# A change to a kernel

A Trainium2 kernel in Tile. Each change is traced through the code before it is run; then its result is given, and at the end why.

## The inputs

The reference program's inputs, by name, type and shape:

~~~text
L0_attn_x: float32 [2, 1024, 512]
L0_attn_Wq: float32 [512, 512]
L0_attn_bq: float32 [512]
L0_attn_Wk: float32 [128, 512]
L0_attn_bk: float32 [128]
L0_attn_Wv: float32 [128, 512]
L0_attn_bv: float32 [128]
L0_attn_Wo: float32 [512, 512]
L0_attn_bo: float32 [512]
L0_ffn_gate_w: float32 [1408, 512]
L0_ffn_up_w: float32 [1408, 512]
L0_ffn_down_w: float32 [512, 1408]
L0_ffn_gate_s: float32 [1408]
L0_ffn_up_s: float32 [1408]
L0_ffn_down_s: float32 [512]
~~~

## The kernel

This version passes the check below.

~~~python
import math
import concourse.bass as bass
import concourse.tile as tile
from concourse import mybir
from concourse.masks import make_identity
F32 = mybir.dt.float32
AF = mybir.ActivationFunctionType
ALU = mybir.AluOpType
AX = mybir.AxisListType
PSUM = bass.MemoryType.PSUM
P = 128
B, T, D = 2, 1024, 512
HQ, HKV, HD = 32, 8, 16
G = HQ // HKV
E = 32
INTER = 1408
NT = T // P
NC = D // P
NF = INTER // P
W = D + 2 * HKV * HD
QK = D + HKV * HD
KV = D + HKV * HD
HALF = 512
NH = T // HALF
TH = HALF // P
SCALE = 1.0 / math.sqrt(HD)
EPS = 1e-5
TB = 512
NB = B * T // TB
TBT = TB // P
def attn_ffn_kernel(tc, x, wqkv, bqkv, wo, bo, rope, wg, wu, wd, gs, us, ds, out):
    nc = tc.nc
    def pool(name, bufs=1, **kw):
        return tc.alloc_tile_pool(name=name, bufs=bufs, **kw)
    base = pool("base")
    ident = base.tile([P, P], F32, name="ident")
    make_identity(nc, ident)
    epst = base.tile([P, 1], F32, name="epst")
    nc.vector.memset(epst, EPS)
    xr = []
    for b in range(B):
        xr_b = base.tile([P, NT, D], F32, name=f"xr{b}")
        xr.append(xr_b)
    dsb = base.tile([P, D], F32, name="dsb")
    gst = base.tile([P, NF], F32, name="gst")
    ust = base.tile([P, NF], F32, name="ust")
    ap1 = pool("ap1")
    ap2 = pool("ap2", 2)
    ap3 = pool("ap3", 3)
    qp1 = pool("qp1", side="right")
    qp2 = pool("qp2", 2, side="right")
    ps_a = pool("ps_a", 3, space=PSUM)
    ps_b = pool("ps_b", 3, space=PSUM)
    ps_v = pool("ps_v", 1, space=PSUM)
    ps_t = pool("ps_t", 1, space=PSUM)
    def load_x(b, t0, t1):
        nc.sync.dma_start(
            out=xr[b][:, t0:t1, :],
            in_=x[b, t0 * P : t1 * P, :].rearrange("(t p) d -> p t d", p=P),
        )
    wqkv_sb = qp1.tile([P, NC, W], F32, name="wqkv_sb")
    bqkv_sb = qp1.tile([P, W], F32, name="bqkv_sb")
    rope_sb = qp1.tile([P, NT, 2, HD], F32, name="rope_sb")
    rows = [qp1.tile([P, NT, W], F32, name=f"rows{b}") for b in range(B)]
    wo_sb = ap1.tile([P, NC, D], F32, name="wo_sb")
    bo_sb = ap1.tile([P, D], F32, name="bo_sb")
    load_x(0, 0, 1)
    for c in range(NC):
        nc.sync.dma_start(out=wqkv_sb[:, c, :], in_=wqkv[:, c, :])
    nc.sync.dma_start(out=bqkv_sb, in_=bqkv.to_broadcast([P, W]))
    nc.sync.dma_start(out=rope_sb, in_=rope)
    load_x(0, 1, 4)
    load_x(0, 4, 8)
    load_x(1, 0, 4)
    load_x(1, 4, 8)
    nc.sync.dma_start(out=wo_sb, in_=wo)
    nc.sync.dma_start(out=bo_sb, in_=bo.to_broadcast([P, D]))
    nc.sync.dma_start(out=dsb, in_=ds.to_broadcast([P, D]))
    nc.sync.dma_start(out=gst, in_=gs)
    nc.sync.dma_start(out=ust, in_=us)
    ka = ap1.tile([P, NT, G, E], F32, name="ka")
    nc.gpsimd.memset(ka, 1.0)
    qas, vas = [], []
    for i in range(2):
        qa = ap1.tile([P, NT, G, E], F32, name=f"qa{i}")
        nc.gpsimd.memset(qa, 0.0)
        qas.append(qa)
    for i in range(3):
        va = ap1.tile([P, NT, E], F32, name=f"va{i}")
        nc.gpsimd.memset(va, 1.0)
        vas.append(va)
    def transposed(src, dst):
        pt = ps_t.tile([P, 4, P], F32, tag="pt", name="pt")
        for c in range(4):
            nc.tensor.transpose(pt[:, c, :], src(c), ident)
        nc.scalar.copy(dst, pt)
    XT, AT = {}, {}
    def qkv_turn(b, t):
        XT[b, t] = qp2.tile([P, NC, P], F32, tag="xT", name="xT")
        transposed(lambda c: xr[b][:, t, c * P : (c + 1) * P], XT[b, t])
    def qkv(b, t):
        xT = XT.pop((b, t))
        raw = qp2.tile([P, W], F32, tag="raw", name="raw")
        for n0, n1 in ((0, D), (D, W)):
            pq = ps_a.tile([P, HALF], F32, tag="pa", name="pq")
            for c in range(NC):
                nc.tensor.matmul(
                    pq[:, 0 : n1 - n0],
                    xT[:, c, :],
                    wqkv_sb[:, c, n0:n1],
                    start=c == 0,
                    stop=c == NC - 1,
                )
            nc.vector.tensor_tensor(raw[:, n0:n1], pq[:, 0 : n1 - n0], bqkv_sb[:, n0:n1], ALU.add)
        nh = HQ + HKV
        heads = raw[:, 0:QK].rearrange("p (h d) -> p h d", d=HD)
        r1 = qp1.tile([P, nh, HD], F32, tag="r1", name="r1")
        r2 = qp1.tile([P, nh, HD], F32, tag="r2", name="r2")
        h2 = HD // 2
        nc.gpsimd.tensor_tensor(
            r1, heads, rope_sb[:, t, 0:1, :].to_broadcast([P, nh, HD]), ALU.mult
        )
        for to, fr in ((0, h2), (h2, 0)):
            nc.gpsimd.tensor_tensor(
                r2[:, :, to : to + h2],
                heads[:, :, fr : fr + h2],
                rope_sb[:, t, 1:2, to : to + h2].to_broadcast([P, nh, h2]),
                ALU.mult,
            )
        nc.gpsimd.tensor_tensor(
            rows[b][:, t, 0:QK],
            r1.rearrange("p h d -> p (h d)"),
            r2.rearrange("p h d -> p (h d)"),
            ALU.add,
        )
        nc.gpsimd.tensor_copy(rows[b][:, t, KV:W], raw[:, KV:W])
    units = [(b, g) for b in range(B) for g in range(HKV)]
    KT, QT, QBT, MX = {}, {}, {}, {}
    def prep_copies(u):
        b, g = units[u]
        nc.gpsimd.tensor_copy(
            ka[:, :, :, 0:HD],
            rows[b][:, :, D + g * HD : D + (g + 1) * HD].unsqueeze(2).to_broadcast([P, NT, G, HD]),
        )
        nc.gpsimd.tensor_copy(
            qas[u % 2][:, :, :, 0:HD],
            rows[b][:, :, g * G * HD : (g + 1) * G * HD].rearrange("p t (j d) -> p t j d", d=HD),
        )
        nc.gpsimd.tensor_copy(
            vas[u % 3][:, :, 0:HD], rows[b][:, :, KV + g * HD : KV + (g + 1) * HD]
        )
        KT[u] = ap3.tile([P, T], F32, tag="KT", name=f"KT{u}")
        QT[u] = ap2.tile([P, T], F32, tag="QT", name=f"QT{u}")
    def turned(rows_of, to, half):
        transposed(
            lambda c: rows_of[:, half * TH + c, :, :].rearrange("p j e -> p (j e)"),
            to[:, half * HALF : (half + 1) * HALF].rearrange("p (c n) -> p c n", n=P),
        )
    def max_pair(u, s, heads):
        t, half = divmod(s, NH)
        if u not in MX:
            MX[u] = ap2.tile([P, NT, G, NH], F32, tag="mx", name=f"mx{u}")
        made = []
        for j in heads:
            pa = ps_a.tile([P, HALF], F32, tag="pa", name="pa")
            nc.tensor.matmul(
                pa,
                QT[u][j * E : j * E + HD, t * P : (t + 1) * P],
                KT[u][j * E : j * E + HD, half * HALF : (half + 1) * HALF],
                start=True,
                stop=True,
            )
            made.append((j, pa))
        for j, pa in made:
            nc.vector.tensor_reduce(MX[u][:, t, j, half : half + 1], pa, AX.X, ALU.max)
    def max_rows(u, half):
        if half == 0:
            QBT[u] = ap2.tile([P, T], F32, tag="QBT", name=f"QBT{u}")
        ts = slice(half * TH, (half + 1) * TH)
        nc.vector.tensor_reduce(
            qas[u % 2][:, ts, :, HD], MX[u][:, ts, :, :], AX.X, ALU.max, negate=True
        )
    def exp_pair(u, s, heads, prob):
        qh, kc = divmod(s, NT)
        made = []
        for j in heads:
            pb = ps_b.tile([P, HALF], F32, tag="pb", name="pb")
            r = slice(j * E, j * E + HD + 1)
            nc.tensor.matmul(
                pb,
                KT[u][r, kc * P : (kc + 1) * P],
                QBT[u][r, qh * HALF : (qh + 1) * HALF],
                start=True,
                stop=True,
            )
            made.append((j, pb))
        for j, pb in made:
            nc.scalar.activation(prob[:, j, :], pb, AF.Exp, scale=SCALE)
    PV = {}
    def av(u, s, prob):
        qh, kc = divmod(s, NT)
        if kc == 0:
            PV[u, qh] = ps_v.tile([P, HALF], F32, tag="pv", name="pv")
        for j in range(G):
            nc.tensor.matmul(
                PV[u, qh][j * E : (j + 1) * E, :],
                vas[u % 3][:, kc, :],
                prob[:, j, :],
                start=kc == 0,
                stop=kc == NT - 1,
            )
        if kc == NT - 1:
            o = ap2.tile([P, HALF], F32, tag="o", name="o")
            nc.vector.tensor_copy(o, PV.pop((u, qh)))
            PV["o"] = (u, qh, o)
    ATT = {}
    def normalise():
        u, qh, o = PV.pop("o")
        b, g = units[u]
        if b not in ATT:
            ATT[b] = ap1.tile([P, NT, D], F32, tag="att", name=f"att{b}")
        pt = ps_t.tile([P, TH, P], F32, tag="pt", name="pt")
        for c in range(TH):
            nc.tensor.transpose(pt[:, c, :], o[:, c * P : (c + 1) * P], ident)
        pt = pt.rearrange("p c (j e) -> p c j e", e=E)
        rec = ap2.tile([P, TH, G], F32, tag="rec", name="rec")
        nc.vector.reciprocal(rec, pt[:, :, :, HD])
        nc.vector.tensor_tensor(
            ATT[b][:, qh * TH : (qh + 1) * TH, g * G * HD : (g + 1) * G * HD].rearrange(
                "p c (j d) -> p c j d", d=HD
            ),
            pt[:, :, :, 0:HD],
            rec.unsqueeze(3).to_broadcast([P, TH, G, HD]),
            ALU.mult,
        )
    def stats(mv_t, row, p):
        st = p.tile([P, 6], F32, tag="st", name="st")
        nc.vector.bn_stats(st, row)
        nc.vector.bn_aggr(mv_t, st)
    def rstd(mv, p, n):
        sd = p.tile([P, n], F32, tag="sd", name="sd")
        nc.scalar.activation(sd, mv[:, :, 1], AF.Sqrt, bias=epst)
        rs = p.tile([P, n], F32, tag="rs", name="rs")
        nc.vector.reciprocal(rs, sd)
        return rs
    MV = {}
    def residual_bias(b):
        nc.gpsimd.tensor_tensor(
            xr[b], xr[b], bo_sb.unsqueeze(1).to_broadcast([P, NT, D]), ALU.add
        )
    def project_turn(b, t):
        AT[b, t] = ap2.tile([P, NC, P], F32, tag="attT", name="attT")
        transposed(lambda c: ATT[b][:, t, c * P : (c + 1) * P], AT[b, t])
    def project(b, t):
        if b not in MV:
            MV[b] = ap2.tile([P, NT, 2], F32, tag="mv", name=f"mv{b}")
        attT = AT.pop((b, t))
        py = ps_a.tile([P, D], F32, tag="pa", name="py")
        for c in range(NC):
            nc.tensor.matmul(py, attT[:, c, :], wo_sb[:, c, :], start=c == 0, stop=c == NC - 1)
        nc.vector.tensor_tensor(xr[b][:, t, :], py, xr[b][:, t, :], ALU.add)
        stats(MV[b][:, t, :], xr[b][:, t, :], ap2)
    def norm1(b):
        rs = rstd(MV[b], ap2, NT)
        for t in range(NT):
            nc.vector.tensor_scalar(
                xr[b][:, t, :],
                xr[b][:, t, :],
                MV[b][:, t, 0:1],
                rs[:, t : t + 1],
                ALU.subtract,
                ALU.mult,
            )
    n_units = len(units)
    n_steps = NH * NT
    beside = {}
    def at(u, s, *calls):
        n = u * n_steps + s
        beside.setdefault(n, []).extend(calls)
    for u in range(n_units):
        if u:
            at(u, 0, lambda u=u: max_rows(u, 1))
            at(u, 1, normalise)
            at(u, 2, lambda u=u: turned(qas[u % 2], QBT[u], 1))
        at(u, 10, normalise)
        if u + 1 < n_units:
            at(u, NT, lambda u=u: max_rows(u + 1, 0))
            at(u, NT + 3, lambda u=u: turned(qas[(u + 1) % 2], QBT[u + 1], 0))
        if u + 2 < n_units:
            at(u, NT + 2, lambda u=u: prep_copies(u + 2))
            for half in range(NH):
                at(u, NT + 4 + 2 * half, lambda u=u, half=half: turned(ka, KT[u + 2], half))
                at(
                    u,
                    NT + 5 + 2 * half,
                    lambda u=u, half=half: turned(qas[u % 2], QT[u + 2], half),
                )
    for b in range(1, B):
        for t in range(NT):
            u, s = (b - 1) * HKV + 2 + t // 2, (3, 6)[t % 2]
            at(u, s, lambda b=b, t=t: qkv_turn(b, t))
            at(u, s + 1, lambda b=b, t=t: qkv(b, t))
        at((b - 1) * HKV + 6, 3, lambda b=b: residual_bias(b))
        for t in range(NT):
            at(b * HKV, t + 1, lambda b=b, t=t: project_turn(b - 1, t))
            at(b * HKV, t + 2, lambda b=b, t=t: project(b - 1, t))
        at(b * HKV, NT + 3, lambda b=b: norm1(b - 1))
    order = tc.manual_schedule()
    order.__enter__()
    qkv_turn(0, 0)
    for t in range(NT):
        if t + 1 < NT:
            qkv_turn(0, t + 1)
        qkv(0, t)
    residual_bias(0)
    for u in (0, 1):
        prep_copies(u)
        for half in range(NH):
            turned(ka, KT[u], half)
            turned(qas[u], QT[u], half)
        if u == 0:
            for s in range(n_steps):
                for heads in ((0, 1), (2, 3)):
                    max_pair(0, s, heads)
            for half in range(NH):
                max_rows(0, half)
                turned(qas[0], QBT[0], half)
    fp = wg_sb = wu_sb = None
    late = None
    for u in range(n_units):
        for s in range(n_steps):
            prob = ap2.tile([P, G, HALF], F32, tag="prob", name="prob")
            for i in range(2):
                exp_pair(u, s, (2 * i, 2 * i + 1), prob)
                if u + 1 < n_units:
                    max_pair(u + 1, s, (2 - 2 * i, 3 - 2 * i))
            if late is not None:
                av(*late)
            late = (u, s, prob)
            for f in beside.get(u * n_steps + s, ()):
                f()
        if u == n_units - 3:
            qp2.release()
            qp1.release()
            fp = pool("fp", side="right")
            wg_sb = fp.tile([P, NC, INTER], F32, name="wg_sb")
            wu_sb = fp.tile([P, NC, INTER], F32, name="wu_sb")
            for c in range(NC):
                nc.sync.dma_start(out=wg_sb[:, c, :], in_=wg[:, c, :])
                nc.sync.dma_start(out=wu_sb[:, c, :], in_=wu[:, c, :])
    av(*late)
    normalise()
    project_turn(B - 1, 0)
    for t in range(NT):
        if t + 1 < NT:
            project_turn(B - 1, t + 1)
        project(B - 1, t)
    norm1(B - 1)
    order.__exit__(None, None, None)
    for p in (ps_t, ps_v, ps_b, ps_a, ap3, ap2, ap1):
        p.release()
    fp1 = pool("fp1")
    fp2 = pool("fp2", 2)
    ps_g = pool("ps_g", 2, space=PSUM)
    ps_u = pool("ps_u", 2, space=PSUM)
    ps_d = pool("ps_d", 2, space=PSUM)
    ps_x = pool("ps_x", 2, space=PSUM)
    wd_sb = fp1.tile([P, NF, D], F32, name="wd_sb")
    nc.sync.dma_start(out=wd_sb, in_=wd)
    def tokens(n, t):
        i = n * TBT + t
        return xr[i // NT][:, i % NT, :]
    def ffn_in(n):
        x1T = fp2.tile([P, NC, TB], F32, tag="x1T", name="x1T")
        for t in range(TBT):
            px = ps_x.tile([P, NC, P], F32, tag="px", name="px")
            for c in range(NC):
                nc.tensor.transpose(px[:, c, :], tokens(n, t)[:, c * P : (c + 1) * P], ident)
            nc.vector.tensor_copy(x1T[:, :, t * P : (t + 1) * P], px)
        return x1T
    def ffn_hidden(x1T, h, f):
        pg = ps_g.tile([P, TB], F32, tag="pg", name="pg")
        pu = ps_u.tile([P, TB], F32, tag="pu", name="pu")
        for w, p in ((wg_sb, pg), (wu_sb, pu)):
            for c in range(NC):
                nc.tensor.matmul(
                    p, w[:, c, f * P : (f + 1) * P], x1T[:, c, :], start=c == 0, stop=c == NC - 1
                )
        sg = fp2.tile([P, TB], F32, tag="sg", name="sg")
        nc.scalar.activation(sg, pg, AF.Sigmoid, scale=gst[:, f : f + 1])
        gg = fp2.tile([P, TB], F32, tag="gg", name="gg")
        nc.vector.scalar_tensor_tensor(gg, pg, gst[:, f : f + 1], sg, ALU.mult, ALU.mult)
        nc.vector.scalar_tensor_tensor(h[:, f, :], pu, ust[:, f : f + 1], gg, ALU.mult, ALU.mult)
    def ffn_out(n, h):
        mv = fp2.tile([P, TBT, 2], F32, tag="mv2", name="mv2")
        for t in range(TBT):
            pd = ps_d.tile([P, D], F32, tag="pd", name="pd")
            for f in range(NF):
                nc.tensor.matmul(
                    pd, h[:, f, t * P : (t + 1) * P], wd_sb[:, f, :], start=f == 0, stop=f == NF - 1
                )
            y = fp2.tile([P, D], F32, tag="y", name="y")
            nc.vector.tensor_tensor(y, pd, dsb, ALU.mult)
            nc.vector.tensor_tensor(tokens(n, t), y, tokens(n, t), ALU.add)
            stats(mv[:, t, :], tokens(n, t), fp2)
        rs = rstd(mv, fp2, TBT)
        for t in range(TBT):
            yo = fp2.tile([P, D], F32, tag="yo", name="yo")
            nc.vector.tensor_scalar(
                yo, tokens(n, t), mv[:, t, 0:1], rs[:, t : t + 1], ALU.subtract, ALU.mult
            )
            i = n * TBT + t
            nc.sync.dma_start(out=out[i // NT, (i % NT) * P : (i % NT + 1) * P, :], in_=yo)
    before = None
    x1T = ffn_in(0)
    for n in range(NB):
        h = fp2.tile([P, NF, TB], F32, tag="h", name="h")
        for f in range(NF):
            ffn_hidden(x1T, h, f)
            if f == 1 and before is not None:
                ffn_out(*before)
        before = (n, h)
        if n + 1 < NB:
            x1T = ffn_in(n + 1)
    ffn_out(*before)
    for p in (ps_x, ps_d, ps_u, ps_g, fp2, fp1, fp, base):
        p.release()
def _laid_out(i):
    import numpy as np
    def chunks(w):
        wt = np.asarray(w).T
        return np.ascontiguousarray(wt.reshape(-1, P, wt.shape[1]).transpose(1, 0, 2))
    qkv = [np.asarray(i[f"L0_attn_{k}"]) for k in ("Wq", "Wk", "Wv")]
    bias = [np.asarray(i[f"L0_attn_{k}"]) for k in ("bq", "bk", "bv")]
    inv = (1.0 / np.float32(10000.0) ** (np.arange(0, HD, 2, dtype=np.float32) / np.float32(HD))).astype(
        np.float32
    )
    ang = np.arange(T, dtype=np.float32)[:, None] * inv[None, :]
    cos, sin = np.cos(ang), np.sin(ang)
    rope = np.stack([np.concatenate([cos, cos], 1), np.concatenate([-sin, sin], 1)], 1)
    rope = rope.astype(np.float32).reshape(NT, P, 2, HD).transpose(1, 0, 2, 3)
    return {
        "x": np.asarray(i["L0_attn_x"]),
        "wqkv": chunks(np.concatenate(qkv, 0)),
        "bqkv": np.concatenate(bias)[None, :],
        "wo": chunks(i["L0_attn_Wo"]),
        "bo": np.asarray(i["L0_attn_bo"])[None, :],
        "rope": rope,
        "wg": chunks(i["L0_ffn_gate_w"]),
        "wu": chunks(i["L0_ffn_up_w"]),
        "wd": chunks(i["L0_ffn_down_w"]),
        "gs": np.asarray(i["L0_ffn_gate_s"]).reshape(NF, P).T,
        "us": np.asarray(i["L0_ffn_up_s"]).reshape(NF, P).T,
        "ds": np.asarray(i["L0_ffn_down_s"])[None, :],
    }
def kernel(**inputs):
    import numpy as np
    import concourse.bacc as bacc
    from concourse.bass_utils import run_bass_kernel_spmd
    nc = bacc.Bacc("TRN2", target_bir_lowering=False, num_devices=1)
    arrays, args = {}, []
    for name, a in _laid_out(inputs).items():
        a = np.ascontiguousarray(a)
        arrays[f"in_{name}_dram"] = a
        args.append(
            nc.dram_tensor(f"in_{name}_dram", a.shape, mybir.dt.from_np(a.dtype), kind="ExternalInput").ap()
        )
    args.append(nc.dram_tensor("out_0_dram", (B, T, D), F32, kind="ExternalOutput").ap())
    with tile.TileContext(nc) as tc:
        attn_ffn_kernel(tc, *args)
    r = run_bass_kernel_spmd(nc, [arrays], core_ids=[0])
    return r.results[0]["out_0_dram"]
~~~

## The check

Each version is built for the chip and then run in the instruction-level simulator with its race detector on. The run must end, and the outputs must be finite and agree with the reference within bounds. A version can fail by a data race, a semaphore race, a deadlock, NaN or inf, wrong values, a read of memory that it has not written, or a refusal by the build. The simulator fills memory that was never written with NaN and refuses most reads of bytes that still belong to an earlier tile. Tile gives a tile its slot at its first write; tiles of one tag take their slots in the order in which the code first writes them, while other ready work may be reordered; a deadlock over slots is found when the kernel is built.

## Change 1, to the kernel above

~~~diff
--- before.py
+++ after.py
@@ -4,10 +4,12 @@
 from concourse import mybir
 from concourse.masks import make_identity
 F32 = mybir.dt.float32
+F32R = mybir.dt.float32r
 AF = mybir.ActivationFunctionType
 ALU = mybir.AluOpType
 AX = mybir.AxisListType
 PSUM = bass.MemoryType.PSUM
+DRAM = bass.MemoryType.DRAM
 P = 128
 B, T, D = 2, 1024, 512
 HQ, HKV, HD = 32, 8, 16
@@ -44,6 +46,7 @@
     dsb = base.tile([P, D], F32, name="dsb")
     gst = base.tile([P, NF], F32, name="gst")
     ust = base.tile([P, NF], F32, name="ust")
+    dram = pool("dram", space=DRAM)
     ap1 = pool("ap1")
     ap2 = pool("ap2", 2)
     ap3 = pool("ap3", 3)
@@ -61,7 +64,6 @@
     wqkv_sb = qp1.tile([P, NC, W], F32, name="wqkv_sb")
     bqkv_sb = qp1.tile([P, W], F32, name="bqkv_sb")
     rope_sb = qp1.tile([P, NT, 2, HD], F32, name="rope_sb")
-    rows = [qp1.tile([P, NT, W], F32, name=f"rows{b}") for b in range(B)]
     wo_sb = ap1.tile([P, NC, D], F32, name="wo_sb")
     bo_sb = ap1.tile([P, D], F32, name="bo_sb")
     load_x(0, 0, 1)
@@ -78,17 +80,21 @@
     nc.sync.dma_start(out=dsb, in_=ds.to_broadcast([P, D]))
     nc.sync.dma_start(out=gst, in_=gs)
     nc.sync.dma_start(out=ust, in_=us)
-    ka = ap1.tile([P, NT, G, E], F32, name="ka")
-    nc.gpsimd.memset(ka, 1.0)
-    qas, vas = [], []
-    for i in range(2):
-        qa = ap1.tile([P, NT, G, E], F32, name=f"qa{i}")
-        nc.gpsimd.memset(qa, 0.0)
-        qas.append(qa)
-    for i in range(3):
-        va = ap1.tile([P, NT, E], F32, name=f"va{i}")
+    qkT = []
+    for b in range(B):
+        qkT_b = dram.tile([2, QK, T], F32, name=f"qkT{b}")
+        qkT.append(qkT_b)
+    vas, mts = [], []
+    for b in range(B):
+        va = ap1.tile([P, NT, HKV, E], F32, name=f"va{b}")
         nc.gpsimd.memset(va, 1.0)
         vas.append(va)
+    ones = ap1.tile([P, P], F32R, name="ones")
+    nc.gpsimd.memset(ones.bitcast(F32), 1.0)
+    for i in range(2):
+        mt = ap1.tile([P, T], F32R, name=f"mt{i}")
+        nc.gpsimd.memset(mt.bitcast(F32), 0.0)
+        mts.append(mt)
     def transposed(src, dst):
         pt = ps_t.tile([P, 4, P], F32, tag="pt", name="pt")
         for c in range(4):
@@ -127,84 +133,115 @@
                 rope_sb[:, t, 1:2, to : to + h2].to_broadcast([P, nh, h2]),
                 ALU.mult,
             )
+        if t % TH == 0:
+            RW[b, t // TH] = qp1.tile([P, TH, QK], F32, tag="rows", name="rows")
         nc.gpsimd.tensor_tensor(
-            rows[b][:, t, 0:QK],
+            RW[b, t // TH][:, t % TH, :],
             r1.rearrange("p h d -> p (h d)"),
             r2.rearrange("p h d -> p (h d)"),
             ALU.add,
         )
-        nc.gpsimd.tensor_copy(rows[b][:, t, KV:W], raw[:, KV:W])
+        nc.gpsimd.tensor_copy(
+            vas[b][:, t, :, 0:HD], raw[:, KV:W].rearrange("p (g d) -> p g d", d=HD)
+        )
+    RW = {}
+    def qk_turn(b, half, c):
+        rows = RW[b, half]
+        pt = ps_t.tile([P, TH, P], F32, tag="pt", name="pt")
+        for t in range(TH):
+            nc.tensor.transpose(pt[:, t, :], rows[:, t, c * P : (c + 1) * P], ident)
+        pt = pt.rearrange("p t n -> p (t n)")
+        hi = qp2.tile([P, HALF], F32R, tag="hi", name="hi")
+        lo = qp2.tile([P, HALF], F32R, tag="lo", name="lo")
+        nc.scalar.copy(hi, pt)
+        nc.vector.tensor_tensor(lo, pt, hi.bitcast(F32), ALU.subtract)
+        for i, x in enumerate((hi, lo)):
+            nc.sync.dma_start(
+                out=qkT[b][i, c * P : (c + 1) * P, half * HALF : (half + 1) * HALF],
+                in_=x.bitcast(F32),
+            )
     units = [(b, g) for b in range(B) for g in range(HKV)]
-    KT, QT, QBT, MX = {}, {}, {}, {}
-    def prep_copies(u):
+    KS, QH, QL, MX, MM = {}, {}, {}, {}, {}
+    def prep(u):
         b, g = units[u]
-        nc.gpsimd.tensor_copy(
-            ka[:, :, :, 0:HD],
-            rows[b][:, :, D + g * HD : D + (g + 1) * HD].unsqueeze(2).to_broadcast([P, NT, G, HD]),
-        )
-        nc.gpsimd.tensor_copy(
-            qas[u % 2][:, :, :, 0:HD],
-            rows[b][:, :, g * G * HD : (g + 1) * G * HD].rearrange("p t (j d) -> p t j d", d=HD),
-        )
-        nc.gpsimd.tensor_copy(
-            vas[u % 3][:, :, 0:HD], rows[b][:, :, KV + g * HD : KV + (g + 1) * HD]
-        )
-        KT[u] = ap3.tile([P, T], F32, tag="KT", name=f"KT{u}")
-        QT[u] = ap2.tile([P, T], F32, tag="QT", name=f"QT{u}")
-    def turned(rows_of, to, half):
-        transposed(
-            lambda c: rows_of[:, half * TH + c, :, :].rearrange("p j e -> p (j e)"),
-            to[:, half * HALF : (half + 1) * HALF].rearrange("p (c n) -> p c n", n=P),
-        )
-    def max_pair(u, s, heads):
+        KS[u] = ap3.tile([P, T], F32R, tag="KS", name=f"KS{u}")
+        QH[u] = ap3.tile([P, T], F32R, tag="QH", name=f"QH{u}")
+        QL[u] = ap3.tile([P, T], F32R, tag="QL", name=f"QL{u}")
+        for j in range(G):
+            for r in range(2):
+                to = slice(j * E + r * HD, j * E + (r + 1) * HD)
+                h = (g * G + j) * HD
+                for x, src in (
+                    (KS[u], qkT[b][r, D + g * HD : D + (g + 1) * HD, :]),
+                    (QH[u], qkT[b][0, h : h + HD, :]),
+                    (QL[u], qkT[b][1, h : h + HD, :]),
+                ):
+                    nc.sync.dma_start(out=x[to, :].bitcast(F32), in_=src)
+    PA, PB = {}, {}
+    def max_pass(u, s, j, i):
         t, half = divmod(s, NH)
         if u not in MX:
             MX[u] = ap2.tile([P, NT, G, NH], F32, tag="mx", name=f"mx{u}")
-        made = []
-        for j in heads:
-            pa = ps_a.tile([P, HALF], F32, tag="pa", name="pa")
-            nc.tensor.matmul(
-                pa,
-                QT[u][j * E : j * E + HD, t * P : (t + 1) * P],
-                KT[u][j * E : j * E + HD, half * HALF : (half + 1) * HALF],
-                start=True,
-                stop=True,
-            )
-            made.append((j, pa))
-        for j, pa in made:
-            nc.vector.tensor_reduce(MX[u][:, t, j, half : half + 1], pa, AX.X, ALU.max)
-    def max_rows(u, half):
-        if half == 0:
-            QBT[u] = ap2.tile([P, T], F32, tag="QBT", name=f"QBT{u}")
+        r = slice(j * E, (j + 1) * E)
+        if i == 0:
+            PA[j] = ps_a.tile([P, HALF], F32, tag="pa", name="pa")
+        nc.tensor.matmul(
+            PA[j],
+            (QH, QL)[i][u][r, t * P : (t + 1) * P],
+            KS[u][r, half * HALF : (half + 1) * HALF],
+            start=i == 0,
+            stop=i == 1,
+        )
+        if i == 1:
+            nc.vector.tensor_reduce(MX[u][:, t, j, half : half + 1], PA.pop(j), AX.X, ALU.max)
+    def max_halves(u, half):
+        neg = ap2.tile([P, TH, G], F32, tag="neg", name="neg")
         ts = slice(half * TH, (half + 1) * TH)
-        nc.vector.tensor_reduce(
-            qas[u % 2][:, ts, :, HD], MX[u][:, ts, :, :], AX.X, ALU.max, negate=True
-        )
-    def exp_pair(u, s, heads, prob):
+        nc.vector.tensor_reduce(neg, MX[u][:, ts, :, :], AX.X, ALU.max, negate=True)
+        MM[u, half] = ap2.tile([P, G, 2, TH], F32R, tag="mm", name="mm")
+        hi, lo = (MM[u, half][:, :, i, :].rearrange("p j t -> p t j") for i in range(2))
+        nc.gpsimd.tensor_copy(hi, neg)
+        nc.gpsimd.tensor_tensor(lo, neg, hi.bitcast(F32), ALU.subtract)
+    def max_turn(u, half):
+        mm = MM.pop((u, half)).bitcast(F32).rearrange("p j i t -> p (j i t)")
+        pt = ps_t.tile([P, HALF], F32, tag="pt", name="pt")
+        nc.tensor.transpose(pt[0:E, 0:P], mm, ident)
+        mr = ap2.tile([E, P], F32R, tag="mr", name="mr")
+        nc.scalar.copy(mr, pt[0:E, 0:P])
+        for j in range(G):
+            for i in range(2):
+                r = (j * 2 + i) * TH
+                nc.sync.dma_start(
+                    out=mts[u % 2][
+                        j * E + i : j * E + i + 1, half * HALF : (half + 1) * HALF
+                    ].bitcast(F32).rearrange("o (t n) -> o t n", n=P),
+                    in_=mr[r : r + TH, :].bitcast(F32),
+                )
+    def exp_pass(u, s, j, i, prob):
         qh, kc = divmod(s, NT)
-        made = []
-        for j in heads:
-            pb = ps_b.tile([P, HALF], F32, tag="pb", name="pb")
-            r = slice(j * E, j * E + HD + 1)
-            nc.tensor.matmul(
-                pb,
-                KT[u][r, kc * P : (kc + 1) * P],
-                QBT[u][r, qh * HALF : (qh + 1) * HALF],
-                start=True,
-                stop=True,
-            )
-            made.append((j, pb))
-        for j, pb in made:
-            nc.scalar.activation(prob[:, j, :], pb, AF.Exp, scale=SCALE)
+        r = slice(j * E, (j + 1) * E)
+        q = slice(qh * HALF, (qh + 1) * HALF)
+        if i == 0:
+            PB[j] = ps_b.tile([P, HALF], F32, tag="pb", name="pb")
+        nc.tensor.matmul(
+            PB[j],
+            ones[r, :] if i == 2 else KS[u][r, kc * P : (kc + 1) * P],
+            (QH[u], QL[u], mts[u % 2])[i][r, q],
+            start=i == 0,
+            stop=i == 2,
+        )
+        if i == 2:
+            nc.scalar.activation(prob[:, j, :], PB.pop(j), AF.Exp, scale=SCALE)
     PV = {}
     def av(u, s, prob):
+        b, g = units[u]
         qh, kc = divmod(s, NT)
         if kc == 0:
             PV[u, qh] = ps_v.tile([P, HALF], F32, tag="pv", name="pv")
         for j in range(G):
             nc.tensor.matmul(
                 PV[u, qh][j * E : (j + 1) * E, :],
-                vas[u % 3][:, kc, :],
+                vas[b][:, kc, g, :],
                 prob[:, j, :],
                 start=kc == 0,
                 stop=kc == NT - 1,
@@ -279,28 +316,25 @@
         beside.setdefault(n, []).extend(calls)
     for u in range(n_units):
         if u:
-            at(u, 0, lambda u=u: max_rows(u, 1))
+            at(u, 0, lambda u=u: max_halves(u, 1))
             at(u, 1, normalise)
-            at(u, 2, lambda u=u: turned(qas[u % 2], QBT[u], 1))
+            at(u, 2, lambda u=u: max_turn(u, 1))
         at(u, 10, normalise)
         if u + 1 < n_units:
-            at(u, NT, lambda u=u: max_rows(u + 1, 0))
-            at(u, NT + 3, lambda u=u: turned(qas[(u + 1) % 2], QBT[u + 1], 0))
+            at(u, NT, lambda u=u: max_halves(u + 1, 0))
+            at(u, NT + 3, lambda u=u: max_turn(u + 1, 0))
         if u + 2 < n_units:
-            at(u, NT + 2, lambda u=u: prep_copies(u + 2))
-            for half in range(NH):
-                at(u, NT + 4 + 2 * half, lambda u=u, half=half: turned(ka, KT[u + 2], half))
-                at(
-                    u,
-                    NT + 5 + 2 * half,
-                    lambda u=u, half=half: turned(qas[u % 2], QT[u + 2], half),
-                )
+            at(u, 2, lambda u=u: prep(u + 2))
     for b in range(1, B):
+        u0 = (b - 1) * HKV
         for t in range(NT):
-            u, s = (b - 1) * HKV + 2 + t // 2, (3, 6)[t % 2]
-            at(u, s, lambda b=b, t=t: qkv_turn(b, t))
-            at(u, s + 1, lambda b=b, t=t: qkv(b, t))
-        at((b - 1) * HKV + 6, 3, lambda b=b: residual_bias(b))
+            u, n = ((u0 + 1 + t // 2, 3 + 3 * (t % 2)), (u0 + 4, 3 * (t - TH) + 2))[t // TH]
+            at(u, n, lambda b=b, t=t: qkv_turn(b, t))
+            at(u, n + 1, lambda b=b, t=t: qkv(b, t))
+        for half in range(NH):
+            for c in range(QK // P):
+                at(u0 + 3 + 2 * half, 3 + c, lambda b=b, half=half, c=c: qk_turn(b, half, c))
+        at(u0 + 6, 3, lambda b=b: residual_bias(b))
         for t in range(NT):
             at(b * HKV, t + 1, lambda b=b, t=t: project_turn(b - 1, t))
             at(b * HKV, t + 2, lambda b=b, t=t: project(b - 1, t))
@@ -312,28 +346,34 @@
         if t + 1 < NT:
             qkv_turn(0, t + 1)
         qkv(0, t)
+        if t % TH == TH - 1:
+            for c in range(QK // P):
+                qk_turn(0, t // TH, c)
     residual_bias(0)
-    for u in (0, 1):
-        prep_copies(u)
-        for half in range(NH):
-            turned(ka, KT[u], half)
-            turned(qas[u], QT[u], half)
-        if u == 0:
-            for s in range(n_steps):
-                for heads in ((0, 1), (2, 3)):
-                    max_pair(0, s, heads)
-            for half in range(NH):
-                max_rows(0, half)
-                turned(qas[0], QBT[0], half)
+    prep(0)
+    prep(1)
+    for s in range(n_steps):
+        for i in range(2):
+            for j in range(G):
+                max_pass(0, s, j, i)
+    for half in range(NH):
+        max_halves(0, half)
+        max_turn(0, half)
+    passes = (
+        "B0 B2 A3 B2 A1 B2 A1 B3 B1 B0 B1 B0 B3 A2 A0 B3 A2 A3 A0 B1"
+    ).split()
     fp = wg_sb = wu_sb = None
     late = None
     for u in range(n_units):
         for s in range(n_steps):
             prob = ap2.tile([P, G, HALF], F32, tag="prob", name="prob")
-            for i in range(2):
-                exp_pair(u, s, (2 * i, 2 * i + 1), prob)
-                if u + 1 < n_units:
-                    max_pair(u + 1, s, (2 - 2 * i, 3 - 2 * i))
+            done = {}
+            for x in passes:
+                i = done[x] = done.get(x, -1) + 1
+                if x[0] == "B":
+                    exp_pass(u, s, int(x[1]), i, prob)
+                elif u + 1 < n_units:
+                    max_pass(u + 1, s, int(x[1]), i)
             if late is not None:
                 av(*late)
             late = (u, s, prob)
@@ -357,7 +397,7 @@
         project(B - 1, t)
     norm1(B - 1)
     order.__exit__(None, None, None)
-    for p in (ps_t, ps_v, ps_b, ps_a, ap3, ap2, ap1):
+    for p in (ps_t, ps_v, ps_b, ps_a, ap3, ap2, ap1, dram):
         p.release()
     fp1 = pool("fp1")
     fp2 = pool("fp2", 2)
~~~

### Trace

1. The diff in order.
- F32R and DRAM names, and a `dram` pool with one buffer.
- `rows` leaves qp1. `ka`, `qas` and the three `va` go. `qkT` (DRAM), two `va` of [P, NT, HKV, E], `ones` and `mts` arrive.
- `qkv` writes `RW[b, half]` (qp1, tag rows, one slot) and `vas[b]`. `qk_turn` writes hi/lo (qp2, two slots each) and then `qkT`.
- `prep` fills KS, QH and QL (ap3, three slots) by DMA from `qkT`.
- `max_pass` (tag pa), `max_halves`, `max_turn` (tags neg, mm, pt, mr, into `mts`) and `exp_pass` (tag pb) replace the pair functions. `av` reads `vas[b]`.
- The `beside` table, the prologue and the unit loop (a 20-entry `passes` list) change. The `dram` release is added.

2. Names. `RW = {}` stands after `qkv` but before any call of it, and the closure looks it up when called. `hi.bitcast(F32)` and `ones.bitcast(F32)` cover the same bytes as their tiles. The memset of `mts` writes 0.0 everywhere, so in each 32-row group rows 2..31 are written before `exp_pass` reads them.

3. Do the products come out right? In group j, KS holds k-hi in rows 0..15 and k-lo in 16..31. QH holds q-hi twice and QL q-lo twice. Pass 0 plus pass 1 gives (q-hi + q-lo)(k-hi + k-lo). Pass 2 takes `ones` against mts rows j*32 and j*32+1, the hi and lo of the negated maximum. The mm tile is laid out j, i, t, so the row after the transpose is j*8 + i*4 + t, and `r = (j * 2 + i) * TH` selects exactly that. The algebra closes.

4. The one-slot `rows` tag. For b=0, half 0 is written by t=0..3, then five `qk_turn` calls read it, then t=4 opens half 1. For b=1, half 0 is filled in units 1 and 2 and turned in unit 3 at steps 3..7. Half 1 opens at unit 4, step 3, ends at step 12, and is turned in unit 5. `prep(8)` runs at unit 6, step 2. All of `qkT[1]` is therefore written earlier in the code, and Tile tracks the DRAM tile's read after write. KS of unit 2 is the third slot; unit 3's prep at unit 1, step 2 needs unit 0's slot, whose readers all precede it.

5. `mts` parity. `max_turn(u + 1, 0)` at step 11 writes the other parity from the one unit u reads. `max_turn(u, 1)` at step 2 writes columns 512..1023, read from step 8. `max_halves(u + 1, 0)` at step 8 follows steps 0..7, which are t 0..3. All indices are filled in time.

6. Space. Left side in bytes: base about 35,700; ap1 is wo 8192 + bo 2048 + va 16384 + ones 512 + mts 8192 + att 16384 = 51,712; ap2 about 28,000; ap3 3·3·4096 = 36,864. That is about 152,300. Right side: wqkv 12288, bqkv 3072, rope 1024, rows 10240, r1 and r2 5120, xT 4096, raw 6144, hi/lo 8192, in all 50,176. The total is about 202,500 against about 208 KiB usable (the Trainium skill's SBUF page). Later fp takes 45,056, which is less. It fits.

7. PSUM pools. `ps_a` 3, `ps_b` 3, `ps_v` 1, `ps_t` 1: eight banks, unchanged, so neither pa nor pb can have more than three open accumulations.

8. The steady list: `B0 B2 A3 B2 A1 B2 A1 B3 B1 B0 B1 B0 B3 A2 A0 B3 A2 A3 A0 B1`. For B: B0 and B2 open, B2 closes on its third pass, B3 and B1 open, making three (B0, B3, B1). B0 closes, then B3, then B1. For A: A3 and A1 open, A1 closes, A2 and A0 open, making three (A3, A2, A0), then all close. At the next step, B0 waits only for readers whose accumulations are complete. The counts close at exactly three for both tags.

9. The prologue does not use that list. It runs `for i in range(2): for j in range(G): max_pass(0, s, j, i)` with G = 4. At s = 0, i = 0:
- j=0: `PA[0] = ps_a.tile(...)`, matmul with start=True, slot 0.
- j=1: slot 1.
- j=2: slot 2.
- j=3: a fourth pa tile, whose first write needs a slot.
The only readers that end a pa tile are the `tensor_reduce` calls under `if i == 1`. None has been issued yet.

10. Could slot 0 be freed anyway? PA[0]'s life runs until its reduce. That reduce needs the matmul of j=0, i=1 (stop=True), which the code writes after the j=3, i=0 matmul. Both sit on TensorE. Outside a fixed order a scheduler could take the ready j=0, i=1 matmul first. This stretch, however, lies between `order = tc.manual_schedule()` / `order.__enter__()` and `order.__exit__`, which by its name keeps the written order. TensorE's own queue completes matmuls in program order, as the Trainium skill's TensorE page states, so the hardware offers no way round either. The j=3 matmul waits for a reduce that waits for a matmul behind it: a cycle.

11. Earlier pa tiles do not ease it. The `pq` tiles of `qkv` are read by VectorE and finish. Even with all three banks free, the fourth request fails. The cycle occurs at the first s and depends on no timing.

12. Remaining places. In `max_turn` the DMA destination is `o t n` = [1, 4, 128] and the source [4, 128]: equal element counts, but whether the builder wants equal ranks is not shown. The destination's partition is dim 0 alone, which the SBUF rule asks. Matmul operands start at partitions 0/32/64/96 on both sides. `hi` and `lo` are written by ScalarE and VectorE into SBUF, and GpSimd's work in `max_halves` is in SBUF only. `lo` in `qk_turn` takes just one input from PSUM, which is allowed.

13. Weighing. Layout, parity, DRAM ordering and space close. The prologue opens four accumulations on three slots before any ends, under a manual order. This is certain whenever that order is kept, and is found when slots are assigned at build. The remaining doubt is whether the order may let the ready second pass move ahead. The forecast is a deadlock over the pa slots.

Verdict before the run: it deadlocks (chance of passing: 9 in 100).

### Result

The version deadlocked.

~~~text
DeadlockException: Deadlock detected!
Tile pa_524 (needed by I-525, InstMatmult from kernel.py::188) is waiting for a slot of tag 'pa' (without tag= or offset=, a tile's tag is its name) of pool 'ps_a' (bufs=3); all of that tag's slots are held by pa_518, pa_520, pa_522.
If the tiles on a line above must be live at the same time, raise bufs= for their tag or give some of them another tag.
  line 509, in kernel: with tile.TileContext(nc) as tc:
~~~

## Trying a fix

Steps 9 and 10 found this fault: pa_518, pa_520 and pa_522 are heads 0 to 2 holding the three banks of `ps_a`, and pa_524 is head 3. A repair can close each head's accumulation before a fourth opens; the prologue's loop order decides that, with no spare bank for `bufs`.

~~~diff
--- before.py
+++ after.py
@@ -354,6 +354,6 @@
     prep(1)
     for s in range(n_steps):
-        for i in range(2):
-            for j in range(G):
+        for j in range(G):
+            for i in range(2):
                 max_pass(0, s, j, i)
     for half in range(NH):
~~~

Each head now opens, adds its second pass and issues its reduce before the next head opens, so a waiting fourth tile waits only on work written before it. The set of products stays the same. The steady list opens at most three tiles per tag and should pass. The remaining risk is what the build error hid: a race or wrong value in the DRAM round trip, the hi and lo split, or `mts`. Indices, parity and space close on recount. Chance of passing: 85 in 100.

The patched version passed the check.

The run confirms that the build finds slots for every `pa` tile and that outputs pass; it does not show how the patched version behaves on a chip, where it was not run. The patch cures the fault for the check and keeps every product. It gives up only the prologue's alternation of heads between the first and second passes. The recounted counts in the tries hold, and no other printed loop needs mending.

## Why change 1 failed

A tile of tag `pa` gives its slot back only after its last reader, so under `tc.manual_schedule()` that reader must not be, or wait for, work that stands behind the first write of a tile that needs the slot on the same engine. The rule comes from the deadlock message and the `bufs` argument; the arithmetic comes from the code. Before the change `max_pair` opened two heads, each with one complete matmul, and wrote both reduces before the next pair.

On a chip. The build stops while the instructions are being ordered, so no program exists and nothing reaches a chip.

The trace in hindsight. Steps 9 and 10 decided it. Recounted, the 20 entries of `passes` never hold more than three tiles of `pa` or of `pb`. The 51,712 and 50,176 bytes, the unit and step numbers of the `rows` turns and the row formula j*8 + i*4 + t also stand.

Step 10 rested partly on a guess, that the order is kept "by its name"; the deadlock settles that the ready second pass did not move ahead. Step 12's doubt about the three-dimensional destination against a two-dimensional source in `max_turn` is settled too: the patched version keeps those lines and passes.

To carry over. When a change splits one matmul per tile into several passes under a manual order, count the tiles of the tag that are held at once, each from its first write to its last reader, in every loop that calls the passes. A tile that has had its last reader no longer counts: `passes` opens A3, A1, A2 and A0 before A3 closes, but A1 has closed by then, so only three are held. The prologue needs its own count against `bufs`, even where the steady list fits.
